# A change to a kernel

A Trainium2 kernel in raw Bass. Each change is traced through the code before it is run; then its result is given, and at the end why.

## The inputs

The reference program's inputs, by name, type and shape:

~~~text
L0_attn_x: float32 [4, 1024, 256]
L0_attn_W_qkv: float32 [768, 256]
L0_attn_W_out: float32 [256, 256]
L0_ffn_shared_w1: float32 [1024, 256]
L0_ffn_shared_b1: float32 [1024]
L0_ffn_shared_w2: float32 [256, 1024]
L0_ffn_shared_b2: float32 [256]
L0_ffn_router_w: float32 [8, 256]
L0_ffn_router_b: float32 [8]
L0_ffn_spec_w1: float32 [8, 1024, 256]
L0_ffn_spec_b1: float32 [8, 1024]
L0_ffn_spec_w2: float32 [8, 256, 1024]
L0_ffn_spec_b2: float32 [8, 256]
~~~

## The kernel

This version passes the check below. Parts that the changes do not touch are left out, as marked.

~~~python
from contextlib import ExitStack, contextmanager
import concourse.bass as bass
from concourse import mybir
F32 = mybir.dt.float32
I32 = mybir.dt.int32
HALF = mybir.dt.bfloat16
ALU = mybir.AluOpType
ACT = mybir.ActivationFunctionType
X = mybir.AxisListType.X
P = 128
B, T, D = 4, 1024, 256
N_TOK = B * T
HEADS, HD = 16, 16
BUCKET = 64
FF = 1024
EXPERTS = 8
TOP = 2
KC = D // P
FC = FF // P
TILES = N_TOK // P
BT = T // P
GH = P // HD
CW = P + GH
NW = CW + GH
TILE = 2 * P
SLOT_TILES = TOP * N_TOK // TILE + EXPERTS - 1
SLOTS = SLOT_TILES * TILE
SHARED = N_TOK // TILE
HEAD = 10
TAIL = HEAD + SLOT_TILES
N_FFN = SHARED + SLOT_TILES
EW = 2 * KC * FF
ALL_W = (EXPERTS + 1) * EW
W_CHUNKS = TILES
# ... lines 35 to 43 stand in the diff
C_TRI = C_MASK + CW
C_ONE = C_TRI + P
C_REV = C_ONE + P
C_SEG = C_REV + EXPERTS
C_THR = C_SEG + EXPERTS * TILES
C_J = C_THR + TILES // 2
C_NEG = C_J + SLOT_TILES
C_RB = C_NEG + 1
C_N = C_RB + EXPERTS
def build(nc, xT_d, x_d, wqkv_d, wout_d, ffn_d, b1_d, b2_d, rw_d, const_d, out_d):
    with ExitStack() as ctx:
        def sb(name, shape, dt):
            return ctx.enter_context(nc.sbuf_tensor(name, shape, dt))
        def sem(name):
            return ctx.enter_context(nc.semaphore(name))
        def sems(name, n):
            return [sem(f"{name}{i}") for i in range(n)]
# ... lines 61 to 66 left out
        const = sb("const", [P, C_N], F32)
# ... lines 68 to 70 left out
        rw = sb("rw", [P, KC, EXPERTS], F32)
        zero = sb("zero", [P, SLOTS * 2 * D // (TILES * P)], HALF)
        logits = sb("logits", [P, TILES, EXPERTS], F32)
        gate = sb("gate", [P, TOP, TILES], F32)
# ... lines 75 to 92 left out
        wqkv = [carve("A", KC * 3 * D, HALF).rearrange("p (c n) -> p c n", c=KC) for _ in range(2)]
# ... lines 94 to 109 left out
        x2T = carve("A", D)
# ... lines 111 to 117 left out
        wqkv_f = region[:, attn_at:attn_at + KC * 3 * D].rearrange("p (c n) -> p c n", c=KC)
        n_te = TILES * EXPERTS
        r_tmp = [region[:, r_at + i * n_te:r_at + (i + 1) * n_te] for i in range(8)]
# ... lines 121 to 125 left out
        yo = [carve("B", 2 * D).rearrange("p (h n) -> p h n", h=2) for _ in range(2)]
# ... lines 127 to 129 left out
        g1 = [carve("B", D) for _ in range(4)]
        g2 = [carve("B", D) for _ in range(4)]
        acc = [carve("B", D) for _ in range(2 * GROUP)]
        cstats = carve("B", 6)
        cmv = carve("B", 2 * GROUP * 2).rearrange("p (q n) -> p q n", n=2)
        cve = carve("B", GROUP)
        crstd = [carve("B", GROUP) for _ in range(2)]
# ... lines 137 to 139 left out
        assert r_at >= sc_at + 2 * GROUP * D and at["A"] >= r_at + 8 * n_te
        bank = [ctx.enter_context(nc.psum_tensor(f"bank{i}", [P, 512], F32)) for i in range(8)]
        Q, KV, EQT, CTX, NUM, ATT, WO, X2B = bank
        ctx_ps = CTX[:, 0:KC * CW].rearrange("p (g n) -> p g n", g=KC)
        num_ps = NUM[:, 0:KC * NW].rearrange("p (g n) -> p g n", g=KC)
        H = bank[0:4]
        Y = bank[4:6]
# ... lines 147 to 153 stand in the diff
        s_num, s_attnT, s_wo = sem("s_num"), sem("s_attnT"), sem("s_wo")
        s_x2T, s_lg = sem("s_x2T"), sem("s_lg")
        s_qmax, s_qsub, s_mask, s_den, s_attn = sem("s_qmax"), sem("s_qsub"), sem("s_mask"), sem("s_den"), sem("s_attn")
        s_res, s_st, s_mv, s_x2, s_lgo = sem("s_res"), sem("s_st"), sem("s_mv"), sem("s_x2"), sem("s_lgo")
        s_expk, s_vc, s_expq, s_qTe = sem("s_expk"), sem("s_vc"), sem("s_expq"), sem("s_qTe")
        s_aTe, s_x2Te, s_xh, s_x2h, s_wh = sem("s_aTe"), sem("s_x2Te"), sem("s_xh"), sem("s_x2h"), sem("s_wh")
        s_wl, s_ve, s_rstd, s_x2l, s_xl, s_x2b = (
            sem("s_wl"), sem("s_ve"), sem("s_rstd"), sem("s_x2l"), sem("s_xl"), sem("s_x2b"))
        s_r, s_rexp, s_rsub, s_hot, s_rank, s_ranked, s_slots = (
            sem("s_r"), sem("s_rexp"), sem("s_rsub"), sem("s_hot"), sem("s_rank"), sem("s_ranked"), sem("s_slots"))
        ld_rows, ld_b2, ld_res, st_y = sems("ld_rows", 2), sems("ld_b2", 2), sems("ld_res", 2), sems("st_y", 2)
        ld_sc, st_sc = sems("ld_sc", 4), sems("st_sc", 4)
        ld_acc, ld_g, st_out = sems("ld_acc", 2 * GROUP), sems("ld_g", GROUP), sems("st_out", 2 * GROUP)
        s_T, s_h, s_y = sem("s_T"), sem("s_h"), sem("s_y")
        s_XT, s_g, s_hh = sem("s_XT"), sem("s_g"), sem("s_hh")
# ... lines 169 to 174 stand in the diff
                eng.wait_ge(semaphore, n)
            if not isinstance(n, int) and (alone or eng.engine == mybir.EngineType.Pool):
                eng.sem_inc(s_passed, 1)
        def live(t, lag, n=TILES):
            return not isinstance(t, int) or 0 <= t - lag < n
        @contextmanager
        def loop(eng, start, end, by):
            with eng.Fori(0, (end - start) // by) as n:
                yield n * by + start
        def steps_A(eng, step):
            for t in range(BT - 1):
                step(t, t)
            with loop(eng, BT - 1, TILES - 1, BT) as t0:
                for j in range(BT):
# ... lines 189 to 203 left out
        out_v = out_d.rearrange("(t p) n -> t p n", p=P)
# ... lines 205 to 221 left out
        def _(sp):
            sp.dma_start(wqkv_f, wqkv_d).then_inc(s_wq, 16)
            sp.dma_start(xT[0], xT_d[:, :, 0:TILE]).then_inc(ld_xT[0], 16)
            sp.dma_start(const[:], const_d).then_inc(s_const, 16)
            sp.dma_start(b2s[:], b2_d[EXPERTS:EXPERTS + 1, :].rearrange("a n -> (a n)").partition_broadcast(P))\
                .then_inc(ld_b2s, 16)
            sp.dma_start(wout, wout_d).then_inc(s_w0, 16)
            sp.dma_start(rw[:], rw_d).then_inc(s_w0, 16)
            sp.dma_start(b1[:], b1_d).then_inc(s_w0, 16)
            sp.dma_start(stage[0], ffn_d[0]).then_inc(ld_w[0], 16)
            zero_v = slot_d.rearrange("s n -> (s n)").rearrange("(t p m) -> t p m", t=TILES, p=P)
            def step(t, k):
                if live(t, 0):
                    wait(sp, s_res, t - 3)
                    sp.dma_start(xr[k % 4], one(x_v, t)).then_inc(ld_xr[k % 4], 16)
                if k % 2 == 0 and live(t, -2) and (isinstance(t, int) or k < BT - 2):
                    wait(sp, s_xl, t)
                    src = xT_d[:, :, (t + 2) * P:(t + 4) * P] if isinstance(t, int) else \
                        xT_d[:, :, bass.ds((t + 2) * P, TILE)]
                    sp.dma_start(xT[half_of(k + 2)], src).then_inc(ld_xT[half_of(k + 2)], 16)
                if not isinstance(t, int) and k == BT - 2:
                    wait(sp, s_xl, t, alone=True)
                    sp.dma_start(xT[0], xT_d[:, :, bass.ds((t + 2) * P, TILE)]).then_inc(ld_xT[0], 16)
                if live(t, 4):
                    wait(sp, s_x2l, t - 3)
                    sp.dma_start(one(tok_v, t - 4), x2s[k % 2]).then_inc(st_rows[k % 2], 16)
                    wait(sp, s_x2b, t - 3)
# ... lines 249 to 270 stand in the diff
            sc_v = tok_d.rearrange("(g t p) n -> g p t n", t=GROUP, p=P)
            y_tok, y_slot = tiles_of(ytok_d), tiles_of(yslot_d)
            def of(view, i):
                return view[i] if isinstance(i, int) else view[bass.ds(i, 1)].rearrange("a p h n -> p (a h) n")
# ... lines 275 to 280 stand in the diff
                        .then_inc(ld_res[j % 2 if isinstance(j, int) else p], 16)
                else:
                    e = sp.value_load(expert_i[0:1, n:n + 1] if isinstance(n, int) else expert_i[0:1, bass.ds(n, 1)],
                                      min_val=0, max_val=EXPERTS - 1)
                    sp.dma_start(b2[p], b2_d[bass.ds(e, 1), :].rearrange("a n -> (a n)").partition_broadcast(P))\
                        .then_inc(ld_b2[p], 16)
            def store_y(i, p, view, j):
# ... lines 288 to 294 stand in the diff
                sp.dma_start(sc[g % 4], sc_v[g]).then_inc(ld_sc[g % 4], 16)
            def head(i, p):
                load_rows(i + 2, p, ffn_tok, i + 2)
# ... lines 298 to 301 left out
            for i in range(HEAD - 2):
# ... lines 303 to 306 left out
                if 4 <= i < GROUPS:
                    load_sc(i)
                head(i, i % 2)
            def load_acc(c):
                i = c // 2 + (SLOT_TILES if c // 2 >= HEAD else 0)
                wait(sp, st_y[i % 2], 16 * (i // 2 + 1))
                wait(sp, st_out[c % (2 * GROUP)], 16 * (c // (2 * GROUP)))
                sp.dma_start(acc[c % (2 * GROUP)], yt_v[c]).then_inc(ld_acc[c % (2 * GROUP)], 16)
# ... lines 315 to 321 left out
            with loop(sp, HEAD, TAIL - 3, 2) as i0:
                for p in range(2):
                    i = i0 + p
                    n = i0 + (p - HEAD)
                    load_rows(i + 2, p, ffn_slot, n + 2)
                    store_y(i, p, y_slot, n)
                    load_addend(i + 2, p, n + 2, None)
            for c in range(2 * GROUP):
                load_acc(c)
            for i in range(TAIL - 3, TAIL):
                p = i % 2
                if i + 2 < TAIL:
                    load_rows(i + 2, p, ffn_slot, i + 2 - HEAD)
                else:
                    load_rows(i + 2, p, ffn_tok, i + 2 - SLOT_TILES)
                store_y(i, p, y_slot, i - HEAD)
# ... lines 338 to 365 stand in the diff
            terms = [(0, 0), (0, 1), (1, 0)]
            def context(u, k, r):
                n = 2 * u + r
                wait(pe, s_mask, n + 1)
                if r == 0:
                    wait(pe, s_expk, u + 1)
                    wait(pe, s_vc, u + 1)
                rows_ = slice(BUCKET * r, BUCKET * (r + 1))
                for g in range(KC):
                    mm = pe.matmul(ctx_ps[:, g, :], ek[k % 2][rows_, g * P:(g + 1) * P], vx[k % 2][rows_, g, :],
                                   start=(k == 0 and r == 0 and g == 0), stop=(k == BT - 1 and r == 1),
                                   skip_group_check=True)
                mm.then_inc(s_ctx, 1)
            def project(out, k, lo, hi):
                for n, (xp, wp) in enumerate(terms):
                    for c in range(KC):
                        mm = pe.matmul(out, xs[k % 2][:, xp * KC + c, :], wqkv[wp][:, c, lo:hi],
                                       start=(n == 0 and c == 0), stop=(n == len(terms) - 1 and c == KC - 1))
                return mm
            def step(t, k):
                if live(t, 1):
                    context(t - 1, (k - 1) % BT, 0)
                    wait(pe, s_expq, t)
                    wait(pe, s_qTe, t - 1)
                    for g in range(KC):
                        mm = pe.transpose(EQT[:, g * P:(g + 1) * P], eq[(k - 1) % 2][:, g * P:(g + 1) * P], ident)
                    mm.then_inc(s_eqT, 1)
                if live(t, 2):
                    wait(pe, s_attn, t - 1)
                    wait(pe, s_aTe, t - 2)
# ... lines 396 to 413 stand in the diff
                    for r in range(2):
                        wait(pe, s_mask, 2 * (t - 1) + r + 1)
                        for g in range(KC):
                            o = g * P + BUCKET * r
                            mm = pe.matmul(num_ps[BUCKET * r:BUCKET * (r + 1), g, :],
                                           qT[(k - 1) % 2][:, o:o + BUCKET], mc[r][:, g, :], start=True, stop=True)
# ... lines 420 to 439 stand in the diff
                wait(pe, s_XT, 2 * i)
                wait(pe, ld_rows[p], 8 * (i - p) + 16)
                for h in range(2):
                    for k in range(4):
                        mm = pe.transpose(TB[h][:, k * P:(k + 1) * P], rows[p][:, h, k * P:(k + 1) * P], ident_h[:])
                    mm.then_inc(s_T, 1)
            def tile(i, p, n, more=True, ranks=False):
                if n is None:
                    base = EXPERTS * EW
                else:
                    e = pe.value_load(expert_i[0:1, n:n + 1] if isinstance(n, int) else expert_i[0:1, bass.ds(n, 1)],
                                      min_val=0, max_val=EXPERTS - 1)
                    base = pe.snap(e * EW)
                def weights(o, width):
                    return W[:, base + o:base + o + width] if n is None else W[:, bass.ds(base + o, width)]
                wait(pe, s_XT, 2 * i + 2)
                for f in range(FC):
                    wait(pe, s_g, 8 * i + f - 3)
                    for m, (part, xpart) in enumerate(terms):
                        for c in range(KC):
                            mm = pe.matmul(H[f % 4][:, 0:TILE], weights(part * ALL_W + c * FF + f * P, P),
# ... lines 461 to 472 stand in the diff
                    pe.wait_ge(s_ranked, 1)
                for f in range(FC):
                    if f % 2 == 0:
                        wait(pe, s_lo, 4 * i + f // 2 + 1)
                    for part, src in ((0, hh), (1, hh), (0, hl)):
                        w2 = weights(part * ALL_W + KC * FF + f * D, D)
                        for h in range(2):
                            mm = pe.matmul(Y[h][:, 0:D], src[:, f, h * P:(h + 1) * P], w2,
                                           start=(f == 0 and part == 0 and src is hh),
                                           stop=(f == FC - 1 and src is hl))
                mm.then_inc(s_y, 1)
            def first(tile):
                turn(0, 0)
                pe.wait_ge(s_wl, W_CHUNKS)
                tile(0, 0, None)
                tile(1, 1, None, ranks=True)
                pe.wait_ge(s_slots, 1)
            ffn_tiles(pe, tile, first)
            tail_tiles(pe, lambda i, p, n: tile(i, p, None, not isinstance(i, int) or i + 1 < N_FFN))
        @block.scalar
        def _(act):
            def split_x(t, k):
                wait(act, ld_xT[half_of(k)], loads(t, k, 4, 1))
                wait(act, s_kv, t - 1)
                act.activation(xs[k % 2][:, 0:KC, :], xT[half_of(k)][:, :, (k % 2) * P:(k % 2 + 1) * P], ACT.Copy)\
                    .then_inc(s_xh, 1)
            def step(t, k):
                if live(t, 1):
                    wait(act, s_eqT, t)
                    wait(act, s_num, t - 2)
                    act.activation(qT[(k - 1) % 2], EQT[:, 0:D], ACT.Copy).then_inc(s_qTe, 1)
                if live(t, 2):
# ... lines 505 to 514 stand in the diff
                    wait(act, s_x2, t - 2)
                    wait(act, st_rows[(k + 1) % 2], loads(t, k, 2, -2 + k % 2))
                    act.activation(x2s[(k + 1) % 2][:, 0:D], x2[(k + 1) % 2], ACT.Copy).then_inc(s_x2h, 1)
                if live(t, 0):
                    wait(act, s_qsub, t + 1)
                    wait(act, s_eqT, t - 1)
                    act.activation(eq[k % 2], qs, ACT.Exp).then_inc(s_expq, 1)
                    wait(act, s_kv, t + 1)
                    wait(act, s_ctx, 2 * (t - 1))
# ... lines 524 to 534 stand in the diff
            def evacuate(i, p):
                for h in range(2):
                    wait(act, s_T, 2 * i + h + 1)
                    act.activation(XT[p][:, :, h, :], TB[h].rearrange("p (k n) -> p k n", k=4), ACT.Copy)\
                        .then_inc(s_XT, 1)
            def high(i, g):
# ... lines 541 to 543 left out
                act.activation(hh[:, 2 * g:2 * g + 2].rearrange("p f n -> p (f n)"), hf[g % 2], ACT.Copy)\
                    .then_inc(s_hh, 1)
            def tile(i, p, n, more=True):
                if n is not None:
                    e = act.value_load(expert_i[0:1, n:n + 1] if isinstance(n, int) else expert_i[0:1, bass.ds(n, 1)],
                                       min_val=0, max_val=EXPERTS - 1)
                for f in range(FC):
                    wait(act, s_h, 8 * i + f + 1)
                    if f % 2 == 0:
                        wait(act, s_lo, 4 * i + f // 2 - 1)
                    bias = b1[:, EXPERTS * FC + f:EXPERTS * FC + f + 1] if n is None else b1[:, bass.ds(e * FC + f, 1)]
                    act.activation(hf[f // 2 % 2][:, f % 2 * TILE:(f % 2 + 1) * TILE], H[f % 4][:, 0:TILE],
                                   ACT.Gelu_apprx_tanh, bias=bias).then_inc(s_g, 1)
                    if f % 2 == 0 and f:
                        high(i, f // 2 - 1)
                high(i, FC // 2 - 1)
                if more:
                    evacuate(i + 1, 1 - p)
            def first(tile):
                act.wait_ge(s_lgo, TILES)
# ... lines 564 to 571 left out
        def _(dve):
            def context_before(k, r):
                if k == 0 and r == 0:
                    dve.memset(mc[0][:, :, 0:CW], 0.0).then_inc(s_mask, 1)
                else:
                    dve.tensor_tensor(mc[r][:, :, 0:CW], ctx_ps, mask.unsqueeze(1).to_broadcast([P, KC, CW]),
                                      ALU.mult).then_inc(s_mask, 1)
# ... lines 579 to 582 left out
            def step(t, k):
                if live(t, 1):
                    wait(dve, s_ctx, 2 * (t - 1) + 1)
                    wait(dve, s_num, t - 1)
                    context_before((k - 1) % BT, 1)
                if live(t, 3):
# ... lines 589 to 592 left out
                    wait(dve, s_x2T, t - 4)
                    dve.tensor_scalar(x2[o], s[o], mv[o][:, 0:1], rstd[o], ALU.subtract, ALU.mult).then_inc(s_x2, 1)
                if live(t, 0):
                    wait(dve, s_q, t + 1)
                    dve.tensor_reduce(qmax, heads(Q[:, 0:D]), X, ALU.max).then_inc(s_qmax, 1)
                    wait(dve, s_qmax, t + 1)
# ... lines 599 to 604 stand in the diff
                    wait(dve, s_den, 3 * (t - 1) + 1)
                    dve.tensor_tensor(by_chunk(den), num_ps[:, :, P:CW], by_chunk(rden), ALU.max).then_inc(s_den, 1)
                    wait(dve, s_den, 3 * (t - 1) + 2)
                    dve.reciprocal(rden, den).then_inc(s_den, 1)
                    wait(dve, s_den, 3 * (t - 1) + 3)
                    wait(dve, s_attnT, t - 2)
                    dve.tensor_tensor(attn[(k - 1) % 2].rearrange("p (g h d) -> p g h d", g=KC, d=HD),
                                      num_ps[:, :, 0:P].rearrange("p g (h d) -> p g h d", d=HD),
                                      by_chunk(rden).unsqueeze(3).to_broadcast([P, KC, GH, HD]), ALU.mult)\
                        .then_inc(s_attn, 1)
                if live(t, 0):
# ... lines 616 to 618 left out
                if live(t, 2):
                    wait(dve, s_wo, t - 1)
                    wait(dve, ld_xr[(k - 2) % 4], loads(t, k, 4, 1 if k % 4 >= 2 else 0))
                    dve.tensor_tensor(s[k % 2], WO[:, 0:D], xr[(k - 2) % 4], ALU.add).then_inc(s_res, 1)
                    wait(dve, s_res, t - 1)
                    dve.bn_stats(stats, s[k % 2]).then_inc(s_st, 1)
# ... lines 625 to 647 stand in the diff
            def then(ins):
                done[0] += 1
                ins.then_inc(s_r, 1)
                dve.wait_ge(s_r, done[0])
            def te(ap):
                return ap.rearrange("p (t e) -> p t e", e=EXPERTS)
            def et(ap):
                return ap.rearrange("p (e t) -> p e t", t=TILES)
            def over_e(ap):
                return ap.unsqueeze(2).to_broadcast([P, TILES, EXPERTS])
            col = [small[:, i * TILES:(i + 1) * TILES] for i in range(8)]
            top1, top2, first_, inv, summed = col[0:5]
            rev = const[:, C_REV:C_REV + EXPERTS].unsqueeze(1).to_broadcast([P, TILES, EXPERTS])
            prob, hot1, hot2, tmp = r_tmp[1], r_tmp[2], r_tmp[3], r_tmp[4]
# ... lines 662 to 666 left out
            def pick(top, hot):
                then(dve.tensor_reduce(top, te(prob), X, ALU.max))
                then(dve.tensor_tensor(te(tmp), te(prob), over_e(top), ALU.is_equal))
                then(dve.tensor_tensor(te(tmp), te(tmp), rev, ALU.mult))
                then(dve.tensor_reduce(first_, te(tmp), X, ALU.max))
                then(dve.tensor_tensor(te(hot), rev, over_e(first_), ALU.is_equal))
            def pick_first():
                pick(top1, hot1)
                then(dve.scalar_tensor_tensor(prob, hot1, -2.0, prob, ALU.mult, ALU.add))
            def pick_second():
                pick(top2, hot2)
                dve.tensor_tensor(r_tmp[0], hot1, hot2, ALU.add).then_inc(s_hot, 1)
            def gates():
                then(dve.tensor_tensor(summed, top1, top2, ALU.add))
# ... lines 681 to 692 stand in the diff
                over = tot[:, 0:EXPERTS * nthr].rearrange("p (e j) -> p e j", j=nthr)
                then(dve.tensor_tensor(over, et(upto)[:, :, TILES - 1].unsqueeze(2).to_broadcast([P, EXPERTS, nthr]),
                                       const[:, C_THR:C_THR + nthr].unsqueeze(1).to_broadcast([P, EXPERTS, nthr]),
                                       ALU.is_gt))
                then(dve.tensor_reduce(n_e, over, X, ALU.add))
                then(dve.tensor_tensor_scan(end_e, const[:, C_ONE:C_ONE + EXPERTS], n_e, 0.0, ALU.mult, ALU.add))
                then(dve.tensor_tensor(base_e, end_e, n_e, ALU.subtract))
                then(dve.tensor_scalar(base_e, base_e, float(TILE), None, ALU.mult))
                then(dve.tensor_tensor(et(excl), et(excl), base_e.unsqueeze(2).to_broadcast([P, EXPERTS, TILES]),
                                       ALU.add))
                dve.wait_ge(s_ranked, 1)
                then(dve.tensor_tensor(te(tmp), te(tmp), excl.rearrange("p (e t) -> p t e", t=TILES), ALU.add))
                for j, hot in enumerate((hot1, hot2)):
                    then(dve.tensor_tensor(hot, hot, tmp, ALU.mult))
                    then(dve.tensor_reduce(slot_f[:, :, j], te(hot), X, ALU.add))
                then(dve.tensor_copy(slot_i[:].rearrange("p t j -> p (t j)"), slot_f[:].rearrange("p t j -> p (t j)")))
                for lo in range(0, SLOT_TILES, TILES):
                    n = min(TILES, SLOT_TILES - lo)
                    a = te(r_tmp[5])[:, 0:n, :]
                    then(dve.tensor_tensor(a, end_e.unsqueeze(1).to_broadcast([P, n, EXPERTS]),
                                           const[:, C_J + lo:C_J + lo + n].unsqueeze(2)
                                           .to_broadcast([P, n, EXPERTS]), ALU.is_le))
                    then(dve.tensor_reduce(expert_f[:, lo:lo + n], a, X, ALU.add))
                then(dve.tensor_scalar(expert_f[:], expert_f[:], float(EXPERTS - 1), None, ALU.min))
                dve.tensor_copy(expert_i[:], expert_f[:]).then_inc(s_slots, 1)
            def low(i, g):
                wait(dve, s_hh, 4 * i + g + 1)
                dve.tensor_tensor(hl[:, 2 * g:2 * g + 2].rearrange("p f n -> p (f n)"), hf[g % 2],
                                  hh[:, 2 * g:2 * g + 2].rearrange("p f n -> p (f n)"), ALU.subtract)\
                    .then_inc(s_lo, 1)
            def outputs(i, p, n, a):
                wait(dve, s_y, i + 1)
                wait(dve, st_y[p], 8 * (i - p))
                if n is None:
                    wait(dve, ld_res[a[0]], a[1])
                    for h in range(2):
                        dve.tensor_tensor(yo[p][:, h, :], Y[h][:, 0:D], res[a[0]][:, h, :], ALU.add).then_inc(s_yo, 1)
                else:
                    wait(dve, ld_b2[p], 8 * (n - p) + 16)
                    for h in range(2):
                        dve.tensor_tensor(yo[p][:, h, :], Y[h][:, 0:D], b2[p], ALU.add).then_inc(s_yo, 1)
# ... lines 734 to 770 stand in the diff
                dve.wait_ge(s_lgo, TILES)
# ... lines 772 to 786 stand in the diff
            def split_x(t, k):
                wait(pool, s_xh, t + 1)
                pool.tensor_tensor(xs[k % 2][:, KC:2 * KC, :], xT[half_of(k)][:, :, (k % 2) * P:(k % 2 + 1) * P],
                                   xs[k % 2][:, 0:KC, :], ALU.subtract).then_inc(s_xl, 1)
            def low_weights(t, k):
                wait(pool, s_wh, t + 1)
                pool.tensor_tensor(w_part(t, 1), stage[k % 2], w_part(t, 0), ALU.subtract).then_inc(s_wl, 1)
            def step(t, k):
                if live(t, -1):
                    split_x(t + 1, (k + 1) % BT if isinstance(t, int) else k + 1)
                if live(t, 3):
                    o = (k + 1) % 2
                    wait(pool, s_x2h, t - 2)
                    pool.tensor_tensor(x2s[o][:, D:2 * D], x2[o], x2s[o][:, 0:D], ALU.subtract).then_inc(s_x2l, 1)
                    wait(pool, st_res[o], loads(t, k, 2, -2 + k % 2))
                    pool.tensor_tensor(x2b[o], x2[o], b2s[:], ALU.add).then_inc(s_x2b, 1)
                if live(t, 1):
                    low_weights(t - 1, k - 1)
                if live(t, 2):
                    wait(pool, s_mv, t - 1)
                    wait(pool, s_rstd, t - 2)
                    pool.tensor_scalar(ve, mv[k % 2][:, 1:2], EPS, None, ALU.add).then_inc(s_ve, 1)
                    wait(pool, s_ve, t - 1)
                    wait(pool, s_x2, t - 3)
                    pool.tensor_tensor(rstd[k % 2], ve, neg, ALU.pow).then_inc(s_rstd, 1)
# ... lines 812 to 832 left out
            for p in range(2):
                pool.wait_ge(st_y[p], 16 * ((TAIL + 1 - p) // 2))
# ... lines 835 to 845 left out
            def inverse_deviation(m, j):
                wait(pool, s_cmv, GROUP * (m + 1))
                pool.tensor_scalar(cve, cmv[:, GROUP * j:GROUP * (j + 1), 1], EPS, None, ALU.add).then_inc(s_cve, 1)
                wait(pool, s_cve, m + 1)
                pool.tensor_tensor(crstd[j], cve, neg.to_broadcast([P, GROUP]), ALU.pow).then_inc(s_crstd, 1)
# ... lines 851 to 858 left out
def kernel(**inputs):
# ... lines 860 to 873 left out
    const = np.zeros((P, C_N), np.float32)
# ... lines 875 to 897 left out
~~~

## The check

Each version is built for the chip and then run in the instruction-level simulator with its race detector on. The run must end, and the outputs must be finite and agree with the reference within bounds. A version can fail by a data race, a semaphore race, a deadlock, NaN or inf, wrong values, a read of memory that it has not written, or a refusal by the build. The simulator fills memory that was never written with NaN and refuses most reads of bytes that still belong to an earlier tile. The race detector takes semaphore waits and drains, with what follows from them, as order. Queue order serves between TensorE's matmuls and transposes, except in the row-tile case below; on another engine it does not order a compute instruction's write after an earlier compute instruction's read, whatever the distance. It also counts as data races, when nothing orders them, two engines on one PSUM bank and 32-partition quadrant, reads included; two matmuls from different row tiles of one tiling mode into one bank and quadrant; and two Pool instructions in which different Q7 cores both read or both write the same 16 partitions, the cores being counted from each operand's start partition. A wait on an engine's compute instruction covers its earlier compute instructions. Most reads of SBUF or PSUM bytes last written under another tensor's name are refused, padding included.

## Change 1, to the kernel above

~~~diff
--- before.py
+++ after.py
@@ -35,9 +35,11 @@
 CHUNK = ALL_W // W_CHUNKS
 NEG = -0.5
 EPS = 1e-5
-A_LAG = 4
+A_LAG = 5
 GROUP = 4
 GROUPS = TILES // GROUP
+IN_YO = TILES - GROUP
+OFFSET = 2
 GUARD = 1e-6 * HD ** 0.5
 C_ID = 0
 C_MASK = C_ID + P
@@ -147,7 +149,7 @@
         TB = [b[:, :].bitcast(HALF)[:, 0:4 * P] for b in bank[6:8]]
         PRE, TOT = bank[4], bank[5]
         s_const, s_wq, s_w0, ld_b2s = sem("s_const"), sem("s_wq"), sem("s_w0"), sem("ld_b2s")
-        s_init, s_passed = sem("s_init"), sem("s_passed")
+        s_init, s_wqh, s_passed = sem("s_init"), sem("s_wqh"), sem("s_passed")
         ld_xT, ld_xr, ld_w = sems("ld_xT", 2), sems("ld_xr", 4), sems("ld_w", 2)
         st_res, st_rows, st_zero = sems("st_res", 2), sems("st_rows", 2), sem("st_zero")
         s_q, s_kv, s_eqT, s_ctx = sem("s_q"), sem("s_kv"), sem("s_eqT"), sem("s_ctx")
@@ -169,6 +171,8 @@
         s_lo, s_yo = sem("s_lo"), sem("s_yo")
         s_idx, s_cadd, s_cst, s_cmv = sem("s_idx"), sem("s_cadd"), sem("s_cst"), sem("s_cmv")
         s_cfin, s_cve, s_crstd = sem("s_cfin"), sem("s_cve"), sem("s_crstd")
+        def sums(c):
+            return acc[c % (2 * GROUP)] if c < IN_YO else yo[(SLOT_TILES + c // 2) % 2][:, c % 2, :]
         block = ctx.enter_context(nc.Block())
         def wait(eng, semaphore, n, alone=False):
             if not isinstance(n, int) or n > 0:
@@ -249,22 +253,11 @@
                     sp.dma_start(one(res_v, t - 4), x2b[k % 2]).then_inc(st_res[k % 2], 16)
                 if live(t, 0):
                     if k == 0 and isinstance(t, int):
-                        sp.wait_ge(s_init, 2)
+                        sp.wait_ge(s_init, 3)
                     sp.dma_start(one(zero_v, t), zero[:]).then_inc(st_zero, 16)
                 if live(t, -1):
                     wait(sp, s_wl, t)
                     sp.dma_start(stage[(k + 1) % 2], one(ffn_d, t + 1)).then_inc(ld_w[(k + 1) % 2], 16)
-            for t in range(BT):
-                step(t, t)
-            with loop(sp, BT, TILES - BT, BT) as t0:
-                for k in range(BT):
-                    step(t0 + k, k)
-            for t in range(TILES - BT, TILES + A_LAG):
-                step(t, t % BT)
-            sp.wait_ge(s_lgo, TILES)
-            for i in range(2):
-                sp.wait_ge(st_res[i], 16 * TILES // 2)
-                sp.wait_ge(st_rows[i], 16 * TILES // 2)
             def tiles_of(view):
                 return view.rearrange("(t h p) n -> t p h n", h=2, p=P)
             ffn_tok, ffn_slot, res_t = tiles_of(tok_d), tiles_of(slot_d), tiles_of(res_d)
@@ -275,6 +268,23 @@
             def load_rows(i, p, view, j):
                 wait(sp, s_T, 2 * (i - 1))
                 sp.dma_start(rows[p], of(view, j)).then_inc(ld_rows[p], 16)
+            for t in range(BT):
+                step(t, t)
+            with loop(sp, BT, TILES - BT, BT) as t0:
+                for k in range(BT):
+                    step(t0 + k, k)
+            for t in range(TILES - BT, TILES + A_LAG):
+                if t == TILES + 1:
+                    sp.wait_ge(s_xl, TILES)
+                    for i in range(2):
+                        sp.wait_ge(st_rows[i], 16 * 2)
+                    for i in range(2):
+                        load_rows(i, i, ffn_tok, i)
+                step(t, t % BT)
+            sp.wait_ge(s_lgo, TILES)
+            for i in range(2):
+                sp.wait_ge(st_res[i], 16 * TILES // 2)
+                sp.wait_ge(st_rows[i], 16 * TILES // 2)
             def load_addend(i, p, n, j):
                 if n is None:
                     sp.dma_start(res[j % 2 if isinstance(j, int) else p], of(res_t, j))\
@@ -288,7 +298,6 @@
                 wait(sp, s_yo, 2 * (i + 1))
                 sp.dma_start(of(view, j), yo[p]).then_inc(st_y[p], 16)
             for i in range(2):
-                load_rows(i, i, ffn_tok, i)
                 load_addend(i, i, None, i)
             def load_sc(g):
                 wait(sp, st_sc[g % 4], 16 * TOP * GROUP * (g // 4))
@@ -338,28 +347,26 @@
                 load_addend(i + 2, p, i + 2 - HEAD if i + 2 < TAIL else None, i + 2 - SLOT_TILES)
             def store_out(c):
                 wait(sp, s_cfin, c + 1)
-                sp.dma_start(out_v[c], acc[c % (2 * GROUP)]).then_inc(st_out[c % (2 * GROUP)], 16)
+                sp.dma_start(out_v[c], sums(c)).then_inc(st_out[c % (2 * GROUP)], 16)
             def tail(n):
                 i = TAIL + n
                 if i + 2 < N_FFN:
                     load_rows(i + 2, i % 2, ffn_tok, i + 2 - SLOT_TILES)
-                for q in range(GROUP):
-                    if 0 < n <= GROUPS:
-                        store_out(GROUP * (n - 1) + q)
-                    if 0 < n < GROUPS - 1 and q:
-                        load_acc(GROUP * (n + 1) + q - 1)
-                if i < N_FFN:
+                for c in range(GROUP * n - OFFSET, GROUP * (n + 1) - OFFSET):
+                    if live(c, GROUP):
+                        store_out(c - GROUP)
+                    if live(c, GROUP + 1, IN_YO - 2 * GROUP):
+                        load_acc(c + GROUP - 1)
+                if i < N_FFN - 2:
                     store_y(i, i % 2, y_tok, i - SLOT_TILES)
                 if i + 2 < N_FFN:
                     sp.dma_start(res[n % 2], res_t[i + 2 - SLOT_TILES]).then_inc(ld_res[n % 2], 16)
-                if 0 < n < GROUPS - 1:
-                    load_acc(GROUP * (n + 1) + GROUP - 1)
-            for n in range(GROUPS + 1):
+            for n in range(GROUPS + 2):
                 tail(n)
             for q in range(2 * GROUP):
                 sp.wait_ge(st_out[q], 16 * TILES // (2 * GROUP))
-            sp.wait_ge(st_y[0], 16 * ((N_FFN + 1) // 2))
-            sp.wait_ge(st_y[1], 16 * (N_FFN // 2))
+            sp.wait_ge(st_y[0], 16 * ((N_FFN - 1) // 2))
+            sp.wait_ge(st_y[1], 16 * ((N_FFN - 2) // 2))
             sp.wait_ge(st_zero, 16 * TILES)
         @block.tensor
         def _(pe):
@@ -396,18 +403,26 @@
                     for g in range(KC):
                         mm = pe.transpose(ATT[:, g * P:(g + 1) * P], attn[k % 2][:, g * P:(g + 1) * P], ident)
                     mm.then_inc(s_attnT, 1)
+                if live(t, 5):
+                    wait(pe, s_x2Te, t - 4)
+                    for g in range(KC):
+                        mm = pe.matmul(X2B[:, D:D + EXPERTS], x2T[:, g * P:(g + 1) * P], rw[:, g, :],
+                                       start=(g == 0), stop=(g == KC - 1))
+                    mm.then_inc(s_lg, 1)
+                if live(t, 0):
+                    wait(pe, s_xl, t + 1)
+                    wait(pe, s_qsub, t)
+                    project(Q[:, 0:D], k, 0, D).then_inc(s_q, 1)
+                    wait(pe, s_vc, t)
+                    if k == 0 and isinstance(t, int):
+                        pe.wait_ge(s_init, 2)
+                    project(KV[:, :], k, D, 3 * D).then_inc(s_kv, 1)
                 if live(t, 4):
                     wait(pe, s_x2, t - 3)
                     wait(pe, s_lgo, t - 4)
                     for g in range(KC):
                         mm = pe.transpose(X2B[:, g * P:(g + 1) * P], x2[k % 2][:, g * P:(g + 1) * P], ident)
                     mm.then_inc(s_x2T, 1)
-                if live(t, 0):
-                    wait(pe, s_xl, t + 1)
-                    wait(pe, s_qsub, t)
-                    project(Q[:, 0:D], k, 0, D).then_inc(s_q, 1)
-                    wait(pe, s_vc, t)
-                    project(KV[:, :], k, D, 3 * D).then_inc(s_kv, 1)
                 if live(t, 1):
                     wait(pe, s_qTe, t)
                     wait(pe, s_attn, t - 1)
@@ -420,20 +435,15 @@
                     mm.then_inc(s_num, 1)
                     context(t - 1, (k - 1) % BT, 1)
                 if live(t, 2):
+                    if k == 2 and isinstance(t, int):
+                        pe.wait_ge(s_w0, 48)
                     wait(pe, s_aTe, t - 1)
                     wait(pe, s_res, t - 2)
                     for g in range(KC):
                         mm = pe.matmul(WO[:, 0:D], attnT[k % 2][:, g * P:(g + 1) * P], wout[:, g, :],
                                        start=(g == 0), stop=(g == KC - 1))
                     mm.then_inc(s_wo, 1)
-                if live(t, 4):
-                    wait(pe, s_x2Te, t - 3)
-                    for g in range(KC):
-                        mm = pe.matmul(X2B[:, D:D + EXPERTS], x2T[:, g * P:(g + 1) * P], rw[:, g, :],
-                                       start=(g == 0), stop=(g == KC - 1))
-                    mm.then_inc(s_lg, 1)
             pe.wait_ge(s_const, 16)
-            pe.wait_ge(s_w0, 48)
             pe.wait_ge(s_init, 1)
             steps_A(pe, step)
             def turn(i, p):
@@ -461,12 +471,13 @@
                                            XT[p][:, xpart * KC + c].rearrange("p h n -> p (h n)"),
                                            start=(m == 0 and c == 0), stop=(m == len(terms) - 1 and c == KC - 1))
                     mm.then_inc(s_h, 1)
+                    if ranks and f == FC // 2:
+                        pe.wait_ge(s_yo, 2 * i)
+                        pe.wait_ge(s_hot, 1)
+                        pe.matmul(PRE[:, 0:n_te], const[:, C_TRI:C_TRI + P], r_tmp[0], start=True, stop=True)
+                        pe.matmul(TOT[:, 0:n_te], const[:, C_ONE:C_ONE + P], r_tmp[0], start=True, stop=True)\
+                            .then_inc(s_rank, 1)
                 wait(pe, s_yo, 2 * i)
-                if ranks:
-                    pe.wait_ge(s_hot, 1)
-                    pe.matmul(PRE[:, 0:n_te], const[:, C_TRI:C_TRI + P], r_tmp[0], start=True, stop=True)
-                    pe.matmul(TOT[:, 0:n_te], const[:, C_ONE:C_ONE + P], r_tmp[0], start=True, stop=True)\
-                        .then_inc(s_rank, 1)
                 if more:
                     turn(i + 1, 1 - p)
                 if ranks:
@@ -505,10 +516,6 @@
                     wait(act, s_attnT, t - 1)
                     wait(act, s_wo, t - 3)
                     act.activation(attnT[k % 2], ATT[:, 0:D], ACT.Copy).then_inc(s_aTe, 1)
-                if live(t, 4):
-                    wait(act, s_x2T, t - 3)
-                    wait(act, s_lg, t - 4)
-                    act.activation(x2T, X2B[:, 0:D], ACT.Copy).then_inc(s_x2Te, 1)
                 if live(t, -1):
                     split_x(t + 1, (k + 1) % BT if isinstance(t, int) else k + 1)
                 if live(t, 3):
@@ -524,11 +531,16 @@
                     act.activation(ek[k % 2], KV[:, 0:D], ACT.Exp).then_inc(s_expk, 1)
                     act.activation(vx[k % 2][:, :, 0:P], KV[:, D:2 * D].rearrange("p (g n) -> p g n", g=KC),
                                    ACT.Copy).then_inc(s_vc, 1)
+                if live(t, 4):
+                    wait(act, s_x2T, t - 3)
+                    wait(act, s_lg, t - 4)
+                    act.activation(x2T, X2B[:, 0:D], ACT.Copy).then_inc(s_x2Te, 1)
                 if live(t, 0):
                     wait(act, ld_w[k % 2], loads(t, k, 2, 1))
                     act.activation(w_part(t, 0), stage[k % 2], ACT.Copy).then_inc(s_wh, 1)
-            act.wait_ge(s_init, 1)
             split_x(0, 0)
+            act.wait_ge(s_wq, 16)
+            act.activation(wqkv[0][:, :, D:3 * D], wqkv_f[:, :, D:3 * D], ACT.Copy).then_inc(s_wqh, 1)
             steps_A(act, step)
             act.wait_ge(s_rsub, 1)
             act.activation(r_tmp[1], r_tmp[0], ACT.Exp).then_inc(s_rexp, 1)
@@ -599,6 +611,12 @@
                     wait(dve, s_expq, t)
                     dve.tensor_tensor(heads(qs), heads(Q[:, 0:D]), qmax.unsqueeze(2).to_broadcast([P, HEADS, HD]),
                                       ALU.subtract).then_inc(s_qsub, 1)
+                if live(t, 5):
+                    wait(dve, s_lg, t - 4)
+                    row = logits[:, t - 5, :] if isinstance(t, int) else \
+                        logits[:, bass.ds(t - 5, 1), :].rearrange("p a e -> p (a e)")
+                    dve.tensor_tensor(row, X2B[:, D:D + EXPERTS], const[:, C_RB:C_RB + EXPERTS], ALU.add)\
+                        .then_inc(s_lgo, 1)
                 if live(t, 1):
                     wait(dve, s_num, t)
                     dve.tensor_copy(by_chunk(rden), num_ps[:, :, CW:NW]).then_inc(s_den, 1)
@@ -625,23 +643,20 @@
                     wait(dve, s_rstd, t - 3)
                     wait(dve, s_st, t - 1, alone=True)
                     dve.bn_aggr(mv[k % 2], stats).then_inc(s_mv, 1)
-                if live(t, 4):
-                    wait(dve, s_lg, t - 3)
-                    row = logits[:, t - 4, :] if isinstance(t, int) else \
-                        logits[:, bass.ds(t - 4, 1), :].rearrange("p a e -> p (a e)")
-                    dve.tensor_tensor(row, X2B[:, D:D + EXPERTS], const[:, C_RB:C_RB + EXPERTS], ALU.add)\
-                        .then_inc(s_lgo, 1)
             for j in range(2):
                 dve.memset(vx[j][:, :, P:CW], 1.0)
             dve.wait_ge(s_wq, 16)
-            dve.tensor_copy(wqkv[0], wqkv_f).then_inc(s_r, 1)
+            dve.tensor_copy(wqkv[0][:, :, 0:D], wqkv_f[:, :, 0:D]).then_inc(s_r, 1)
+            dve.wait_ge(s_r, 1)
+            dve.tensor_tensor(wqkv[1][:, :, 0:D], wqkv_f[:, :, 0:D], wqkv[0][:, :, 0:D], ALU.subtract).then_inc(s_init, 1)
+            dve.wait_ge(s_wqh, 1)
+            dve.tensor_tensor(wqkv[1][:, :, D:3 * D], wqkv_f[:, :, D:3 * D], wqkv[0][:, :, D:3 * D], ALU.subtract)\
+                .then_inc(s_init, 1)
             dve.wait_ge(s_const, 16)
             for j in range(2):
                 for g in range(KC):
                     dve.tensor_scalar(mc[j][:, g, CW:NW], mask[:, P:CW], GUARD, None, ALU.mult)
             dve.tensor_copy(ident_h[:], ident)
-            dve.wait_ge(s_r, 1)
-            dve.tensor_tensor(wqkv[1], wqkv_f, wqkv[0], ALU.subtract).then_inc(s_init, 1)
             dve.memset(zero[:], 0.0).then_inc(s_init, 1)
             steps_A(dve, step)
             done = [1]
@@ -681,12 +696,13 @@
                 then(dve.reciprocal(inv, summed))
                 then(dve.tensor_tensor(gate[:, 0, :], top1, inv, ALU.mult))
                 then(dve.tensor_tensor(gate[:, 1, :], top2, inv, ALU.mult))
-            def place():
-                tot, upto, excl = r_tmp[5], r_tmp[6], r_tmp[7]
-                n_e, end_e, base_e = col[5][:, 0:EXPERTS], col[6][:, 0:EXPERTS], col[7][:, 0:EXPERTS]
+            tot, upto, excl = r_tmp[5], r_tmp[6], r_tmp[7]
+            def ranks():
                 dve.wait_ge(s_rank, 1)
                 then(dve.tensor_copy(et(tot), TOT[:, 0:n_te].rearrange("p (t e) -> p e t", e=EXPERTS)))
                 dve.tensor_copy(tmp, PRE[:, 0:n_te]).then_inc(s_ranked, 1)
+            def place():
+                n_e, end_e, base_e = col[5][:, 0:EXPERTS], col[6][:, 0:EXPERTS], col[7][:, 0:EXPERTS]
                 then(dve.tensor_tensor_scan(upto, const[:, C_SEG:C_SEG + n_te], tot, 0.0, ALU.mult, ALU.add))
                 then(dve.tensor_tensor(excl, upto, tot, ALU.subtract))
                 nthr = TILES // 2
@@ -734,37 +750,41 @@
             def combine(c):
                 b, q = c % (2 * GROUP), c % GROUP
                 if live(c, 0):
-                    wait(dve, ld_acc[b], 16 * (c // (2 * GROUP) + 1))
+                    if c < IN_YO:
+                        wait(dve, ld_acc[b], 16 * (c // (2 * GROUP) + 1))
+                    else:
+                        wait(dve, s_yo, 2 * (c // 2 + SLOT_TILES + 1))
                     wait(dve, ld_g[q], 32 * (c // GROUP + 1))
-                    dve.scalar_tensor_tensor(acc[b], g1[q], gate[:, 0, c:c + 1], acc[b], ALU.mult, ALU.add)\
+                    dve.scalar_tensor_tensor(sums(c), g1[q], gate[:, 0, c:c + 1], sums(c), ALU.mult, ALU.add)\
                         .then_inc(s_cadd, 1)
                 if live(c, GROUP):
                     o = (c - GROUP) % (2 * GROUP)
                     wait(dve, s_crstd, c // GROUP)
-                    dve.tensor_scalar(acc[o], acc[o], cmv[:, o, 0:1], crstd[o // GROUP][:, q:q + 1],
+                    dve.tensor_scalar(sums(c - GROUP), sums(c - GROUP), cmv[:, o, 0:1], crstd[o // GROUP][:, q:q + 1],
                                       ALU.subtract, ALU.mult).then_inc(s_cfin, 1)
                 if live(c, 0):
                     if q:
                         mean_variance(c - 1)
                     wait(dve, s_cadd, 2 * c + 1)
-                    dve.scalar_tensor_tensor(acc[b], g2[q], gate[:, 1, c:c + 1], acc[b], ALU.mult, ALU.add)\
+                    dve.scalar_tensor_tensor(sums(c), g2[q], gate[:, 1, c:c + 1], sums(c), ALU.mult, ALU.add)\
                         .then_inc(s_cadd, 1)
                     wait(dve, s_cadd, 2 * c + 2)
-                    dve.bn_stats(cstats, acc[b]).then_inc(s_cst, 1)
+                    dve.bn_stats(cstats, sums(c)).then_inc(s_cst, 1)
+                    if q == GROUP - 1:
+                        mean_variance(c)
             def mean_variance(c):
                 wait(dve, s_cst, c + 1)
                 dve.bn_aggr(cmv[:, c % (2 * GROUP), :], cstats).then_inc(s_cmv, 1)
-            def tile(i, p, n, c0=None, between=()):
+            def tile(i, p, n, c0=None, between={}):
                 for g in range(4):
                     low(i, g)
                     if c0 is not None:
                         combine(c0 + g)
-                    if g < len(between):
-                        between[g]()
+                    for part in between.get(g, ()):
+                        part()
                 if c0 is None:
                     outputs(i, p, n, (p, 8 * (i - p) + 16))
                 else:
-                    mean_variance(c0 + GROUP - 1)
                     m = i - TAIL
                     outputs(i, p, None, (m % 2, 16 * (HEAD // 2 + m // 2 + 1)))
             def first(tile):
@@ -772,15 +792,13 @@
                 then(dve.tensor_reduce(top1, logits[:], X, ALU.max))
                 dve.tensor_tensor(te(r_tmp[0]), logits[:], over_e(top1), ALU.subtract).then_inc(s_rsub, 1)
                 router_softmax()
-                tile(0, 0, None, between=(pick_first, pick_second))
-                tile(1, 1, None, between=(gates, lambda: None, lambda: None, place))
+                tile(0, 0, None, between={3: (pick_first, pick_second)})
+                tile(1, 1, None, between={0: (gates,), 2: (ranks,), 3: (place,)})
             ffn_tiles(dve, tile, first)
             for i in range(TAIL, N_FFN):
-                tile(i, i % 2, None, GROUP * (i - TAIL))
-            for c in range(GROUP * (N_FFN - TAIL), TILES + GROUP):
+                tile(i, i % 2, None, GROUP * (i - TAIL) - OFFSET)
+            for c in range(GROUP * (N_FFN - TAIL) - OFFSET, TILES + GROUP):
                 combine(c)
-                if c % GROUP == GROUP - 1 and live(c, 0):
-                    mean_variance(c)
         @block.gpsimd
         def _(pool):
             neg = const[:, C_NEG:C_NEG + 1]
~~~

### Trace

1. Hunks, in order.
- Constants: `A_LAG` 4→5, `IN_YO` = 28, `OFFSET` = 2.
- New semaphore `s_wqh`.
- `sums(c)`: `acc[c % 8]` for c < 28, else a half of `yo`.
- SP: the `zero` store waits `s_init` 3; the step loops move down.
- SP: `load_rows(0)` and `load_rows(1)` are issued at t = 33, after `s_xl` 32 and `st_rows` 32.
- SP: those two loads leave the block after `sp.wait_ge(s_lgo, TILES)`.
- SP tail: stores and `load_acc` shift by 2, no `store_y` for i = 53, 54, new final `st_y` counts.
- PE: the logits matmul into `X2B[:, D:D + EXPERTS]` runs at lag 5; projections come before the `X2B` transposes; `s_init` 2 before KV.
- PE: `s_w0` 48 moves to t = 2.
- PE: the `PRE`/`TOT` matmuls (banks 4, 5) move to f = 4.
- ACT, two hunks: the `x2T` copy moves later; `s_init` wait removed; ACT casts `wqkv[0][:, :, D:3 * D]`.
- DVE, two hunks: logits add at lag 5; the weight split is in two parts, with three `s_init` increments.
- DVE: `ranks` split from `place`.
- DVE, two hunks: `combine` uses `sums`, `mean_variance` moves inside, `between` is a dict, c0 shifts by 2.

2. Start-up. DVE increments `s_init` after the Q low part (1), the KV low part (2) and the `zero` memset (3). PE reads columns 0:D after `s_init` 1 and D:3D after `s_init` 2. The second subtract follows `dve.wait_ge(s_wqh, 1)`, so it also covers ACT's cast. SP's 3 covers `zero`. The ACT Copy goes from fp32 SBUF to bf16 SBUF, a legal operand pair. `mc[..., CW:NW]` and `ident_h` are now written after increment 2; PE reads `mc` after `s_mask`, a later DVE instruction, which covers both. `wout` is first read at t = 2, right after `pe.wait_ge(s_w0, 48)`, and `rw` at t = 5. What `wqkv_f` and `xs` overlay is in lines left out.

3. Bank 7 (`X2B`) inside the steps. Can two engines meet there? At t = 5, PE waits `s_x2Te` 1 (ACT's copy of tile 0, step 4) and multiplies; DVE waits `s_lg` 1, reads, and raises `s_lgo` to 1; PE's transposes of tile 1 wait `s_lgo` 1; ACT waits `s_x2T` 2 and `s_lg` 1. At t = 20 the values are 16, 16, 16, then 17 and 16. At t = 35 the transposes of tile 31 wait `s_lgo` 31. At t = 36 only the matmul (`s_x2Te` 32) and DVE's add (`s_lg` 32) remain. The four accesses form one chain up to that last add.

4. Cycle in the steps? PE's wait on `s_lgo` t − 4 needs DVE's add of step t. That add follows `s_q` t + 1 and `s_lg` t − 4, both raised earlier in PE's step t, and `s_expq` t from ACT's step t − 1. DVE's `s_num` t wait comes after the add. No engine waits on something behind its own wait.

5. The early row loads. `ffn_tok[0]` and `ffn_tok[1]` are token tiles 0 to 3. Tile u is stored with `st_rows[u % 2]`, so 32 on each covers tiles 0 to 3. On the SBUF side, `s_xl` 32 covers the last reads of `xT`. Where `rows` is carved is left out, so this overlay is not judged.

6. What else did the old position of those loads order? In the passing code they stood after `sp.wait_ge(s_lgo, TILES)`, so `ld_rows[0]` = 16 implied DVE's last logits add. PE's `first` begins with `turn(0, 0)`, whose waits are `wait(pe, s_XT, 2 * i)`, skipped because n = 0, and `wait(pe, ld_rows[p], 8 * (i - p) + 16)` = 16. It writes `TB[h]`, with `TB` built from `bank[6:8]`; by `Q, KV, EQT, CTX, NUM, ATT, WO, X2B = bank`, `TB[0]` is `WO` and `TB[1]` is `X2B`.
- Bank 6: DVE's last `WO` read (step 33) precedes its `s_x2` 32 (step 34), which PE waits for at step 35. Ordered.
- Bank 7, ACT: PE waited `s_x2Te` 32 at step 36. Ordered.
- Bank 7, DVE: the add that reads `X2B[:, 256:264]` for tile 31 raises `s_lgo` to 32. PE's highest `s_lgo` wait is 31. PE's last waits, `s_x2` 32 and `s_x2Te` 32, go back to DVE's steps 34 and 35, before that add. `ld_rows[0]` now goes back to `s_xl` 32 and `st_rows` 32, from before step 33. ACT's and DVE's `first` wait for `s_lgo` 32; PE's printed `first` does not, and its `s_wl` wait comes after the turn.

`TB[1]` spans 512 bf16 = bytes 0 to 1023 and DVE reads bytes 1024 to 1055, so the bytes are disjoint, but the bank and all four quadrants are shared. The Trainium skill, "PSUM — Partial Sum Buffer", states that a TensorE write and a VectorE read of one bank and quadrant collide even at different columns, and the check counts this as a data race. The body of `ffn_tiles` is left out; on the printed lines nothing orders the four h = 1 transposes against DVE's add.

7. Ranks. At i = 1, f = 4, PE waits `s_yo` 2, so tile 0's reads of banks 4 and 5 are done, and `s_hot` 1. DVE reaches both inside its tile 0, which needs `s_y` 1, already raised. `ranks` runs after `low(1, 2)`, which needs ACT past f = 6; PE's `s_ranked` wait comes after f = 7. The Y matmuls follow `s_ranked` 1, and `place` waits on it before reading `tmp`. Closed.

8. Tail counts. `SLOT_TILES` = 39, `TAIL` = 49, `N_FFN` = 55. `sums(28)` and `sums(29)` are `yo[53 % 2]`, and `sums(30)` and `sums(31)` are `yo[0]` of tile 54. The waits are `s_yo` 108 and 110, the counts after `outputs(53)` and `outputs(54)`. DVE's c0 runs −2, 2, … 18, and the last loop runs 22 to 35, so c = 0 to 35 each come once. SP's c runs −2 to 37: stores cover 0 to 31, and `load_acc` for c = 5 to 24 covers 8 to 27. `load_acc(8)` waits `st_out[0]` 16, from `store_out(0)` at c = 4. `load_acc(27)` waits `st_y[0]` 16·27, from tile 52 stored at n = 3. Final counts: even tiles 0 to 52 give 27 = 54 // 2, odd tiles 1 to 51 give 26 = 53 // 2. Each `res` reload (i ≤ 52) still follows `store_y(i)` and its `s_yo` wait. All agree.

9. `cstats`. `mean_variance(3)` reads it; `combine(4)` rewrites it after `s_cadd` 10, a later DVE instruction whose wait covers the read. `s_crstd` 1 needs `s_cmv` 4, raised in `combine(3)`. No fault here.

10. Weighing. Steps 2 to 4 and 7 to 9 close. Step 5 leaves an overlay unjudged; it would come earlier and would also be a data race. Step 6 is unordered on every schedule: PE's `turn(0, 0)` writes bank 7 with no path from `s_lgo` 32. The forecast is a PSUM bank race at the hand-over from the steps to the first FFN tile.

Verdict before the run: it fails with a data race (chance of passing: 6 in 100).

### Result

The version failed with a data race.

~~~text
PsumBankConflict: PSUM bank conflict (core 0): DVE READ(bank7) and the earlier PE WRITE(bank7) both use PSUM bank 7, partitions 0-31, and nothing orders them: the earlier instruction is PE instruction #968 and engine DVE is only synchronized with PE instructions through #960.
Prior Instruction I-1765 :  PE Matmult out=[dt.bfloat16@bank7_set+384:[[1024, 128], [1, 128]]] in=[dt.bfloat16@ident_h_set:[[128, 128], [1, 128]], dt.bfloat16@region_set+896:[[26432, 128], [1, 128]]] start_tensor_calc=True stop_tensor_calc=True is_transpose=True tile_size=(128, 128) tile_position=(0, 0)  update:S[s_T]++1
Current Instruction I-6278 : DVE TensorTensor wait:S[s_lg]>=32 out=[dt.float32@logits_set+248:[[256, 128], [1, 8]]] in=[dt.float32@bank7_set+256:[[512, 128], [1, 8]], dt.float32@const_set+840:[[848, 128], [1, 8]]] op=AluOpType.add  update:S[s_lgo]++1
~~~

## Trying a fix

Step 6 found it: PE #968, the transpose into bank 7 that raises `s_T`, meets DVE's add behind `s_lg` 32. DVE knows PE only through #960. The moved `load_rows` calls removed the old order; PE's `first` needs a wait for `s_lgo` at `TILES` ahead of `turn(0, 0)`.

~~~diff
--- before.py
+++ after.py
@@ -494,4 +494,5 @@
                 mm.then_inc(s_y, 1)
             def first(tile):
+                pe.wait_ge(s_lgo, TILES)
                 turn(0, 0)
                 pe.wait_ge(s_wl, W_CHUNKS)
~~~

`s_lgo` reaches 32 only when DVE's add for tile 31 has ended, so every transpose of `turn(0, 0)` now follows it. No cycle arises: that add needs `s_lg` 32, which PE raises in step 36, before `first`. The row loads stay early. The run stopped at this fault, so the later `yo` reuse and tail could still hide another; their recounted waits close, but left-out lines leave some doubt. Chance of passing: 88 in 100.

The patched version passed the check.

The passing run confirms that the wait closes the race; a chip was not tried. The patch cures the fault and keeps the early row loads and the lag of 5. It also holds back the h = 0 transposes into bank 6, which were already ordered, and so gives up their overlap with DVE's add. A wait between the two values of h, for the first turn alone, would hold back only bank 7.

## Why change 1 failed

The rule is that two engines on one PSUM bank and quadrant need an order between them even where their bytes are disjoint. The check counts the pair as a race. Before the change, `sp.wait_ge(s_lgo, TILES)` ahead of the row loads gave that order through `ld_rows[0]`. The Trainium skill, "PSUM — Partial Sum Buffer", states that such a TensorE write and VectorE read collide, giving error 1004 and mostly wrong reads, so a chip is exposed whenever the two overlap.

The trace in hindsight. Step 6 decided it by asking what the old position of the row loads ordered. Its counts hold: `s_x2` 32 comes from DVE's step 34, and `s_x2Te` 32 is ACT's step 35 copy of the transposes that waited `s_lgo` 31, which DVE's add for tile 30 raises in step 35. Step 6 left room for a wait in the left-out `ffn_tiles`; the message shows that no wait there closes the pair. The overlays left open in steps 2 and 5 raised nothing in the patched version, which keeps those lines. The run showed no second fault behind the first.

To carry over. When a DMA is moved ahead of a wait on the issuing engine, list everything its completion semaphore used to imply for the consumer. Where the consumer then uses a PSUM bank, perhaps under another name (`TB[1]` is `X2B`), check that a wait, direct or through other engines, still orders it after the last accesses of other engines to that bank and quadrant, even at disjoint columns.
